# A change to a kernel

A Trainium2 kernel in raw Bass. Each change is traced through the code before it is run; then its result is given, and at the end why.

## The inputs

From the reference program:

~~~python
kernel_name = 'mk_macaron_d1_jaxref_r8_12f43a'
~~~

The reference program's inputs, by name, type and shape:

~~~text
L0_attn_x: float32 [8, 1024, 128]
L0_attn_w_q: float32 [128, 128]
L0_attn_w_k: float32 [128, 128]
L0_attn_w_v: float32 [128, 128]
L0_ffn_input_ids: int32 [2, 64]
L0_ffn_gate_w: float32 [16, 128]
L0_ffn_gate_b: float32 [16]
L0_ffn_w13: float32 [16, 128, 128]
L0_ffn_w2: float32 [16, 128, 64]
L0_ffn_w13_s: float32 [128, 128]
L0_ffn_w2_s: float32 [128, 64]
~~~

## The kernel

This version passes the check below. Parts that the changes do not touch are left out, as marked.

~~~python
from contextlib import ExitStack
import numpy as np
import concourse.bass as bass
from concourse import mybir
P = 128
B, M, D = 8, 1024, 128
INTER, NEXP, TOPK = 64, 16, 4
ROUTE_SCALE = 2.5
EPS = 1e-5
TILE = 512
NB = TILE // P
TILES = B * M // TILE
PAIRS = NEXP * INTER // P
UNITS = PAIRS + 1
QB = M // P
SCORE_SCALE = float(1.0 / np.sqrt(np.float32(D)))
MASKED = -3.0e38
SENTINEL, TAKEN = -3.0e38, 3.0e38
TINY = 1.0e-30
ROUTE = 15
PT_CHUNKS = 12
F32 = mybir.dt.float32
F32R = mybir.dt.float32r
ALU = mybir.AluOpType
ACT = mybir.ActivationFunctionType
AX_X = mybir.AxisListType.X
G_BANK, U_BANK, YT_BANK, CT_BANK, Y_BANK, T_BANK = (0, 1), (2, 3), 4, 5, 6, 7
PT_BANK, O_BANK, M_BANK = 4, 6, (5, 7)
STEP_ITEMS = [[("xnT", 0), ("xnT", 1)], [("qkv", 0), ("qkv", 1), ("qkv", 2)], [("qkv", 3), ("qkT", 0), ("qkv", 4)],
              [("qkv", 5), ("qkT", 1)], [("qkv", 6), ("qkv", 7)], [("qkT", 2)], [("qkT", 3)], []]
ITEMS = [item for step in STEP_ITEMS for item in step]
ROPE_BUFS = 4
EARLY = 2
COMB_LOADS = 2
def macaron(nc, x, w13T, w2T, wqkvT, gwT, gate_b, ident_d, mask_d, cos_d, sin_d, comb_d, out):
    x_v = x.rearrange("b (n p) d -> p (b n) d", p=P)
    out_v = out.rearrange("b (n p) d -> p (b n) d", p=P)
    with ExitStack() as ctx:
        def sb(name, shape, dt=F32):
            return ctx.enter_context(nc.sbuf_tensor(name, shape, dt))
        def sem(name):
            return ctx.enter_context(nc.semaphore(name))
        bank = ctx.enter_context(nc.psum_tensor("bank", [P, 8, 512], F32))
        X = sb("X", [P, (B + 1) * QB, D])
        ident = sb("ident", [P, P])
        w13_h = sb("w13_h", [P, UNITS * 2 - 1, P], F32R)
        w13_l = sb("w13_l", [P, UNITS * 2 - 1, P], F32R)
        w2_h = sb("w2_h", [P, UNITS, D], F32R)
        w2_l = sb("w2_l", [P, UNITS, D], F32R)
        wqkv_h = sb("wqkv_h", [P, 3 * D], F32R)
        wqkv_l = sb("wqkv_l", [P, 3 * D], F32R)
        gw_f = sb("gw_f", [P, NEXP])
        gw_hl = sb("gw_hl", [P, 2 * NEXP], F32R)
        gb = sb("gb", [P, NEXP])
        mask = sb("mask", [P, P], F32R)
        ident_r = sb("ident_r", [P, P], F32R)
        cos = sb("cos", [P, QB, 2, D])
        sin = sb("sin", [P, QB, 2, D])
        neg_half = sb("neg_half", [P, QB])
        stats = sb("stats", [P, QB, 6])
        mv = sb("mv", [P, QB, 2])
        var_eps = sb("var_eps", [P, QB])
        rstd = sb("rstd", [P, QB])
        xn = sb("xn", [P, QB, D])
        xh = [sb(f"xh{q}", [P, TILE], F32R) for q in range(2)]
        xl = [sb(f"xl{q}", [P, TILE], F32R) for q in range(2)]
        logit0 = sb("logit0", [P, NB, NEXP])
        near0 = sb("near0", [P, NB, NEXP])
        logit = sb("logit", [P, NB, NEXP])
        gsilu = sb("gsilu", [P, NB, NEXP])
        rlogit = sb("rlogit", [P, NB, NEXP])
        score = sb("score", [P, NB, NEXP])
        biased = sb("biased", [P, NB, NEXP + TOPK])
        top8 = sb("top8", [P, NB, 8])
        take = sb("take", [P, NB, 8])
        marked = sb("marked", [P, NB, NEXP + TOPK])
        chosen = sb("chosen", [P, NB, NEXP])
        wsel = sb("wsel", [P, NB, NEXP])
        wsum = sb("wsum", [P, NB])
        rsum = sb("rsum", [P, NB])
        comb = sb("comb", [P, NB, NEXP])
        combT = [sb(f"combT{q}", [NEXP, TILE]) for q in range(2)]
        h_h = [sb(f"h_h{k}", [P, TILE], F32R) for k in range(3)]
        h_l = [sb(f"h_l{k}", [P, TILE], F32R) for k in range(3)]
        qkv_both = sb("qkv_both", [P, 2, QB, 3 * D])
        qkv = [qkv_both[:, p, :, :] for p in range(2)]
        rope_c = [sb(f"rope_c{p}", [P, 2, D]) for p in range(ROPE_BUFS)]
        rope_s = [sb(f"rope_s{p}", [P, 2, D]) for p in range(ROPE_BUFS)]
        rot = [sb(f"rot{p}", [P, 2, D]) for p in range(ROPE_BUFS)]
        qkT = [sb(f"qkT{p}", [P, 2, 2, M], F32R) for p in range(2)]
        qkT_h = [qkT[p][:, 0, :, :] for p in range(2)]
        qkT_l = [qkT[p][:, 1, :, :] for p in range(2)]
        negmax = [sb(f"negmax{p}", [P, 1]) for p in range(2)]
        rowsum = [sb(f"rowsum{p}", [P, QB]) for p in range(2)]
        rrow = [sb(f"rrow{p}", [P, QB]) for p in range(2)]
        prob = [sb(f"prob{p}", [P, M]) for p in range(2)]
        probT = [sb(f"probT{p}", [P, QB, P]) for p in range(2)]
        comb_b = [qkT[q][:].bitcast(F32).rearrange("p a w m -> p (a w m)").rearrange("p (j t) -> p j t", t=TILE)
                  for q in range(2)]
        silu = [prob[q][:, 0:TILE] for q in range(2)]
        weighted = [prob[q][:, TILE:2 * TILE] for q in range(2)]
        h = [probT[q][:, 0:NB, :].rearrange("p a c -> p (a c)") for q in range(2)]
        yT = probT[0][:, NB:2 * NB, :].rearrange("p a c -> p (a c)")
        staged = qkv_both[:].rearrange("p a n d -> p (a n d)").rearrange("p (n c) -> p n c", c=P)
        parts, at = {}, 0
# ... lines 106 to 135 left out
        route_step = sem("route_step")
        combT_ready = sem("combT_ready")
        combT_done = sem("combT_done")
        gate_ready = sem("gate_ready")
        comb_written = sem("comb_written")
# ... lines 141 to 147 left out
        down_done = sem("down_done")
        yT_done = sem("yT_done")
        y_ready = sem("y_ready")
        x_done = sem("x_done")
# ... lines 152 to 176 left out
        early = slice(0, 2 * EARLY), slice(2 * EARLY, 2 * UNITS - 1)
        def wait(eng, s, n):
            if not isinstance(n, int) or n > 0:
                eng.wait_ge(s, n)
        def tile_blocks(T):
            return bass.ds(NB * T, NB)
        def ln_count(T):
            return T + 1 + ln_count.phase
        def ffn_phase(base):
            ln_count.phase = base // TILES
        block = ctx.enter_context(nc.Block())
        @block.sync
        def _(sp):
            def load(dst, src, s):
                sp.dma_start(dst, src).then_inc(s, 16)
            load(X[:, 0:NB, :], x_v[:, 0:NB, :], x_loaded[0])
            load(ident[:], ident_d, gate_loaded)
            load(gw_f[:], gwT, gate_loaded)
            load(gb[:], gate_b, gate_loaded)
# ... lines 196 to 200 left out
            def comb_rows(T, q):
                sp.wait_ge(combT_done, T + 1)
                sp.dma_start(comb_d[q], combT[q][:]).then_inc(comb_written, 16)
                sp.wait_ge(comb_written, 16 * (T + 1))
                src = comb_d[q].rearrange("(j a) t -> a j t", a=2)
                n = PAIRS // COMB_LOADS
                for g in range(COMB_LOADS):
                    for a in range(2):
                        sp.dma_start(comb_b[q][a * INTER:(a + 1) * INTER, n * g:n * (g + 1), :],
                                     src[a:a + 1, n * g:n * (g + 1), :].to_broadcast([INTER, n, TILE])
                                     ).then_inc(comb_loaded[g], 16)
            def store(t):
                sp.wait_ge(x_done, TILES + 1 + t)
                sp.dma_start(out_v[:, tile_blocks(t), :], X[:, tile_blocks(t), :]).then_inc(stored, 16)
            def ffn(base, stores):
                comb_rows(base, 0)
                if stores:
                    sp.wait_ge(scores_ready, B * QB)
                else:
                    load(wqkv_f, wqkvT, attn_loaded)
                    load(mask_f, mask_d, attn_loaded)
                    load(cos[:], cos_d, attn_loaded)
                    load(sin[:], sin_d, attn_loaded)
                comb_rows(base + 1, 1)
                with sp.Fori(0, TILES // 2 - 1) as k:
                    for q in range(2):
                        comb_rows(base + 2 * k + 2 + q, q)
                        if stores:
                            store(2 * k + q)
                if stores:
                    store(TILES - 2)
                    store(TILES - 1)
# ... lines 233 to 237 left out
        def _(pool):
# ... lines 239 to 243 left out
            def low_half(lo, f, hi, done):
                nc.gpsimd.tensor_tensor(lo, f, hi.bitcast(F32), ALU.subtract).then_inc(done, 1)
            def ffn_rstd(T):
                pool.wait_ge(var_done, ln_count(T))
                nc.gpsimd.tensor_tensor(rstd[:, 0:NB], var_eps[:, 0:NB], neg_half[:, 0:NB],
                                        ALU.pow).then_inc(rstd_done, 1)
            def ffn_tile(T, q, last):
                for j in range(UNITS):
                    g, k = (q + j) % 2, j % 3
                    if j == 0:
                        wait(pool, h_lo_done, UNITS * T)
                    elif j == PAIRS:
                        pool.wait_ge(h_lo_done, UNITS * T + j)
                    pool.wait_ge(h_hi_done, UNITS * T + j + 1)
                    if j < PAIRS:
                        low_half(h_l[k][:], h[g], h_h[k][:], h_lo_done)
                    else:
                        low_half(h_h[k][INTER:P, :], h[g][0:INTER, :], h_h[k][0:INTER, :], h_lo_done)
                    if j == 5 and not last:
                        ffn_rstd(T + 2)
            def ffn(base):
                ffn_phase(base)
                ffn_rstd(base)
                ffn_rstd(base + 1)
                if base == 0:
                    pool.wait_ge(w13_hi[1], 1)
                    low_half(w13_l[:, early[1], :], w13_f[:, early[1], :], w13_h[:, early[1], :], w13_split[1])
                    pool.wait_ge(w2_hi, 1)
                    low_half(w2_l[:], w2_f, w2_h[:], w2_split)
                ffn_tile(base, 0, False)
                if base == 0:
                    pool.wait_ge(h_lo_done, UNITS)
                    pool.wait_ge(wqkv_hi, 1)
                    low_half(wqkv_l[:], wqkv_f, wqkv_h[:], wqkv_split)
                with pool.Fori(0, TILES // 2 - 1) as k:
                    ffn_tile(base + 2 * k + 1, 1, False)
                    ffn_tile(base + 2 * k + 2, 0, False)
                ffn_tile(base + TILES - 1, 1, True)
                pool.wait_ge(h_lo_done, UNITS * (base + TILES))
            def attn_rstd(b):
                pool.wait_ge(a_var_done, b + 1)
                nc.gpsimd.tensor_tensor(rstd[:], var_eps[:], neg_half[:], ALU.pow).then_inc(a_rstd_done, 1)
            def rope(b, p, n):
                s = n % ROPE_BUFS
                pool.wait_ge(qkv_done, QB * b + n + 1)
                src = qkv[p][:, n, 0:2 * D].rearrange("p (w i e) -> p w i e", w=2, e=2)[:, :, :, ::-1]
                nc.gpsimd.tensor_tensor(rope_s[s][:].rearrange("p w (i e) -> p w i e", e=2), src,
                                        sin[:, n, :, :].rearrange("p w (i e) -> p w i e", e=2),
                                        ALU.mult).then_inc(rope_s_done, 1)
                pool.wait_ge(rope_s_done, QB * b + n + 1)
                pool.wait_ge(rope_c_done, QB * b + n + 1)
                wait(pool, qkT_ready, QB // 2 * b + (n - ROPE_BUFS) // 2 + 1)
                nc.gpsimd.tensor_tensor(rot[s][:], rope_c[s][:], rope_s[s][:], ALU.add).then_inc(rot_done, 1)
            def attn_prep(b, p):
                for n in range(QB):
                    rope(b, p, n)
                attn_rstd(b + 1)
            ffn(0)
            pool.wait_ge(attn_loaded, 16 * 4)
            attn_rstd(0)
            attn_prep(0, 0)
            with pool.Fori(0, B // 2 - 1) as k:
                attn_prep(2 * k + 1, 1)
                attn_prep(2 * k + 2, 0)
            attn_prep(B - 1, 1)
            ffn(TILES)
        @block.scalar
        def _(act):
            def copy(dst, src):
                return nc.scalar.activation(dst, src, ACT.Copy)
            def ffn_xh(T, q):
                act.wait_ge(xnT_ready, T + 1)
                copy(xh[q][:], bank[:, T_BANK, :]).then_inc(xh_done, 1)
            def ffn_gsilu(T):
                act.wait_ge(route_step, ROUTE * T + 4)
                nc.scalar.activation(gsilu[:], logit[:], ACT.Silu).then_inc(gsilu_done, 1)
            def ffn_combT(T, q):
                act.wait_ge(combT_ready, T + 1)
                wait(act, comb_written, 16 * (T - 1))
                copy(combT[q][:], bank[0:NEXP, CT_BANK, :]).then_inc(combT_done, 1)
            def ffn_silu(T, q, j):
                g = (q + j) % 2
                rows = P if j < PAIRS else INTER
                act.wait_ge(gate_ready, UNITS * T + j + 1)
                if j >= 2:
                    act.wait_ge(weighted_done, PAIRS * T + j - 1)
                elif j == 1:
                    wait(act, h_done, UNITS * T)
                else:
                    wait(act, weighted_done, PAIRS * T)
                nc.scalar.activation(silu[g][0:rows, :], bank[0:rows, G_BANK[g], :], ACT.Silu).then_inc(silu_done, 1)
            def ffn_h_hi(T, q, j):
                rows = P if j < PAIRS else INTER
                act.wait_ge(h_done, UNITS * T + j + 1)
                wait(act, down_done, UNITS * T + j - 2)
                copy(h_h[j % 3][0:rows, :], h[(q + j) % 2][0:rows, :]).then_inc(h_hi_done, 1)
            def ffn_yT(T):
                act.wait_ge(down_done, UNITS * (T + 1))
                wait(act, y_ready, T)
                copy(yT, bank[:, Y_BANK, :]).then_inc(yT_done, 1)
            def ffn_tile(T, q, first, last, start):
                if not last:
                    ffn_xh(T + 1, 1 - q)
                for j in range(UNITS):
                    if j == 6 and not last:
                        ffn_combT(T + 1, 1 - q)
                    ffn_silu(T, q, j)
                    if j >= 1:
                        ffn_h_hi(T, q, j - 1)
                    elif not first:
                        ffn_h_hi(T - 1, 1 - q, UNITS - 1)
                    if j == 2:
                        if not first:
                            ffn_yT(T - 1)
                        if not last:
                            ffn_gsilu(T + 1)
            def ffn(base):
                start = base == 0
                if start:
                    act.wait_ge(gate_loaded, 16 * 3)
                    copy(gw_hl[:, 0:NEXP], gw_f[:]).then_inc(gw_hi, 1)
                    act.wait_ge(w13_loaded[0], 16)
                    copy(w13_h[:, early[0], :], w13_f[:, early[0], :]).then_inc(w13_hi[0], 1)
                ffn_xh(base, 0)
                if start:
                    act.wait_ge(w13_loaded[1], 16)
                    copy(w13_h[:, early[1], :], w13_f[:, early[1], :]).then_inc(w13_hi[1], 1)
                ffn_gsilu(base)
                if start:
                    act.wait_ge(w2_loaded, 16)
                    copy(w2_h[:], w2_f).then_inc(w2_hi, 1)
                ffn_combT(base, 0)
                ffn_tile(base, 0, True, False, start)
                if start:
                    act.wait_ge(attn_loaded, 16 * 4)
                    copy(wqkv_h[:], wqkv_f).then_inc(wqkv_hi, 1)
                    copy(mask[:], mask_f).then_inc(consts_rounded, 1)
                    copy(ident_r[:], ident[:]).then_inc(consts_rounded, 1)
                with act.Fori(0, TILES // 2 - 1) as k:
                    ffn_tile(base + 2 * k + 1, 1, False, False, False)
                    ffn_tile(base + 2 * k + 2, 0, False, False, False)
                T = base + TILES - 1
                ffn_tile(T, 1, False, True, False)
                ffn_h_hi(T, 1, UNITS - 1)
                ffn_yT(T)
            def attn_item(item, b, p):
                kind, n = item
                m = M_BANK[ITEMS.index(item) % 2]
                if kind == "xnT":
                    act.wait_ge(a_xnT_ready, 2 * b + n + 1)
                    copy(xh[n][:], bank[:, m, :]).then_inc(a_xh_done, 1)
                elif kind == "qkv":
                    act.wait_ge(qkv_ready, QB * b + n + 1)
                    copy(qkv[p][:, n, :], bank[:, m, 0:3 * D]).then_inc(qkv_done, 1)
                else:
                    act.wait_ge(qkT_ready, QB // 2 * b + n + 1)
                    copy(qkT_h[p][:, :, 2 * P * n:2 * P * (n + 1)],
                         bank[:, m, :].rearrange("p (w c) -> p w c", w=2)).then_inc(qkT_h_done, 1)
            def attn_exp(b, p, i):
                s, w = i % 2, (i + 1) * P
                act.wait_ge(negmax_done, QB * b + i + 1)
                if i >= 2:
                    act.wait_ge(probT_ready, PT_CHUNKS * b + chunk_index(i - 2, 1) + 1)
                else:
                    wait(act, probT_ready, PT_CHUNKS * (b - 1) + chunk_index(QB - 2 + i, 1) + 1)
                nc.scalar.activation(prob[s][:, 0:w],
                                     bank[:, 2 * s:2 * s + 2, :].rearrange("p a c -> p (a c)")[:, 0:w],
                                     ACT.Exp, bias=negmax[s][:],
                                     accum_out=rowsum[p][:, i:i + 1]).then_inc(exp_done, 1)
            def attn_probT(b, i, c):
                s, m = i % 2, chunk_index(i, c)
                blocks = min(4, i + 1 - 4 * c)
                act.wait_ge(probT_ready, PT_CHUNKS * b + m + 1)
                if c == 0 and i >= 2:
                    act.wait_ge(pv_ready, QB * b + i - 1)
                elif c == 0:
                    wait(act, pv_ready, QB * (b - 1) + QB - 1 + i)
                copy(probT[s][:, 4 * c:4 * c + blocks, :].rearrange("p a c -> p (a c)"),
                     bank[:, PT_BANK, 0:blocks * P]).then_inc(probT_done, 1)
            def attn_batch(b, p, last):
                for i in range(QB):
                    items = [] if last else STEP_ITEMS[i]
                    attn_probT(b, i, 0)
                    for item in items[:1]:
                        attn_item(item, b + 1, 1 - p)
                    if i >= 4:
                        attn_probT(b, i, 1)
                    if i + 1 < QB:
                        attn_exp(b, p, i + 1)
                    elif not last:
                        attn_exp(b + 1, 1 - p, 0)
                    for item in items[1:]:
                        attn_item(item, b + 1, 1 - p)
            ffn(0)
            for item in ITEMS:
                attn_item(item, 0, 0)
            attn_exp(0, 0, 0)
            attn_batch(0, 0, False)
            with act.Fori(0, B // 2 - 1) as k:
                attn_batch(2 * k + 1, 1, False)
                attn_batch(2 * k + 2, 0, False)
            attn_batch(B - 1, 1, True)
            ffn(TILES)
        @block.vector
        def _(dve):
            def low_half(lo, f, hi, done):
                nc.vector.tensor_tensor(lo, f, hi.bitcast(F32), ALU.subtract).then_inc(done, 1)
            def ln_stats(blocks, first_block, done, at=0):
                for n in range(blocks):
                    ins = nc.vector.bn_stats(stats[:, at + n, :], X[:, bass.ds(first_block + n, 1), :].rearrange("p a d -> p (a d)"))
                ins.then_inc(done, 1)
            def ln_mean_var(blocks, count, mv_sem, var_sem):
                for n in range(blocks):
                    ins = nc.vector.bn_aggr(mv[:, n, :], stats[:, n, :])
                ins.then_inc(mv_sem, 1)
                dve.wait_ge(mv_sem, count)
                nc.vector.tensor_scalar_add(var_eps[:, 0:blocks], mv[:, 0:blocks, 1], EPS).then_inc(var_sem, 1)
            def ln_apply(blocks, first_block, done, at=0):
                for n in range(at, at + blocks):
                    ins = nc.vector.tensor_scalar(xn[:, n, :], X[:, bass.ds(first_block + n - at, 1), :].rearrange("p a d -> p (a d)"),
                                                  mv[:, n, 0:1], rstd[:, n:n + 1], ALU.subtract, ALU.mult)
                ins.then_inc(done, 1)
            def ffn_xl(T, q):
                dve.wait_ge(xh_done, T + 1)
                nc.vector.tensor_tensor(xl[q][:], bank[:, T_BANK, :], xh[q][:].bitcast(F32),
                                        ALU.subtract).then_inc(xl_done, 1)
            def ffn_logit(T):
                r = ROUTE * T
                dve.wait_ge(logits_ready, T + 1)
                nc.vector.reduce_sum(logit0[:], bank[:, T_BANK, 0:NB * 2 * NEXP].rearrange("p (n a e) -> p n e a", n=NB, a=2),
                                     AX_X).then_inc(route_step, 1)
                dve.wait_ge(route_step, r + 1)
                nc.vector.tensor_scalar(near0[:], logit0[:], -TINY, TINY, ALU.max, ALU.min).then_inc(route_step, 1)
                dve.wait_ge(route_step, r + 2)
                nc.vector.tensor_tensor(near0[:], near0[:], logit0[:], ALU.is_equal).then_inc(route_step, 1)
                dve.wait_ge(route_step, r + 3)
                nc.vector.scalar_tensor_tensor(logit[:], near0[:], 2 * TINY, logit0[:], ALU.mult, ALU.add).then_inc(route_step, 1)
            def ffn_recip(T):
                dve.wait_ge(route_step, ROUTE * T + 4)
                nc.vector.reciprocal(rlogit[:], logit[:]).then_inc(route_step, 1)
            def ffn_score(T):
                r = ROUTE * T
                dve.wait_ge(gsilu_done, T + 1)
                dve.wait_ge(route_step, r + 5)
                nc.vector.tensor_tensor(score[:], gsilu[:], rlogit[:], ALU.mult).then_inc(route_step, 1)
                dve.wait_ge(route_step, r + 6)
                nc.vector.tensor_tensor(biased[:, :, 0:NEXP], score[:],
                                        gb[:].rearrange("p (a e) -> p a e", a=1).to_broadcast([P, NB, NEXP]),
                                        ALU.add).then_inc(route_step, 1)
            def ffn_biased(T):
                dve.wait_ge(route_step, ROUTE * T + 7)
            def ffn_max(T):
                for n in range(NB):
                    ins = nc.vector.max(top8[:, n, :], biased[:, n, 0:NEXP])
                ins.then_inc(route_step, 1)
            def ffn_top(T):
                dve.wait_ge(route_step, ROUTE * T + 8)
                nc.vector.tensor_copy(take[:, :, 0:TOPK], top8[:, :, 0:TOPK]).then_inc(route_step, 1)
            def ffn_take(T):
                dve.wait_ge(route_step, ROUTE * T + 9)
            def ffn_mark(T):
                for n in range(NB):
                    ins = nc.vector.match_replace(marked[:, n, :], take[:, n, :], biased[:, n, :], TAKEN)
                ins.then_inc(route_step, 1)
            def ffn_comb(T):
                r = ROUTE * T
                dve.wait_ge(route_step, r + 10)
                nc.vector.tensor_tensor(chosen[:], marked[:, :, 0:NEXP], biased[:, :, 0:NEXP],
# ... lines 512 to 518 left out
                dve.wait_ge(route_step, r + 14)
                wait(dve, combT_ready, T)
                nc.vector.scalar_tensor_tensor(comb[:], wsel[:], ROUTE_SCALE,
                                               rsum[:].rearrange("p (n e) -> p n e", e=1).to_broadcast([P, NB, NEXP]),
                                               ALU.mult, ALU.mult).then_inc(route_step, 1)
            def ffn_weighted(T, q, j):
                dve.wait_ge(silu_done, UNITS * T + j + 1)
                dve.wait_ge(comb_loaded[j * COMB_LOADS // PAIRS], 32 * (T + 1))
                nc.vector.tensor_tensor(weighted[j % 2], silu[(q + j) % 2], comb_b[q][:, j, :], ALU.mult).then_inc(weighted_done, 1)
            def ffn_h(T, q, j):
                g = (q + j) % 2
                wait(dve, h_lo_done, UNITS * T + j - 1)
                if j < PAIRS:
                    dve.wait_ge(weighted_done, PAIRS * T + j + 1)
                    dve.wait_ge(up_ready, PAIRS * T + j + 1)
                    nc.vector.tensor_tensor(h[g], weighted[j % 2], bank[:, U_BANK[j % 2], :], ALU.mult).then_inc(h_done, 1)
                else:
                    dve.wait_ge(silu_done, UNITS * T + j + 1)
                    nc.vector.tensor_tensor(h[g][0:INTER, :], silu[g][0:INTER, :], bank[INTER:P, G_BANK[g], :],
                                            ALU.mult).then_inc(h_done, 1)
            def ffn_stats(T, Tx):
                ln_stats(NB, NB * Tx, stats_done)
            def ffn_mean_var(T):
                ln_mean_var(NB, ln_count(T), mv_done, var_done)
            def ffn_xn(T, Tx):
                dve.wait_ge(rstd_done, ln_count(T))
                wait(dve, xnT_ready, T)
                ln_apply(NB, NB * Tx, xn_done)
            def residual(T, Tx):
                dve.wait_ge(y_ready, T + 1)
                xt = X[:, tile_blocks(Tx), :]
                nc.vector.scalar_tensor_tensor(xt, bank[:, YT_BANK, :].rearrange("p (n d) -> p n d", n=NB), 0.5, xt,
                                               ALU.mult, ALU.add).then_inc(x_done, 1)
            def ffn_tile(T, Tx, q, first, last):
                for j in range(UNITS):
                    if not last:
                        if j == 3:
                            ffn_biased(T + 1)
                        elif j == 4:
                            ffn_take(T + 1)
                        elif j == 6:
                            dve.wait_ge(stats_done, ln_count(T + 2))
                    if j < PAIRS:
                        ffn_weighted(T, q, j)
                    if not last:
                        if j == 2:
                            ffn_recip(T + 1)
                        elif j == 3:
                            ffn_max(T + 1)
                        elif j == 4:
                            ffn_mark(T + 1)
                    ffn_h(T, q, j)
                    if not last:
                        if j == 0:
                            ffn_xl(T + 1, 1 - q)
                        elif j == 1:
                            ffn_logit(T + 1)
                        elif j == 2:
                            ffn_score(T + 1)
                        elif j == 3:
                            ffn_top(T + 1)
                        elif j == 4:
                            ffn_comb(T + 1)
                        elif j == 5:
                            ffn_stats(T + 2, Tx + 2)
                        elif j == 6:
                            ffn_mean_var(T + 2)
                        elif j == 7:
                            ffn_xn(T + 2, Tx + 2)
                    if j == 6 and not first:
                        residual(T - 1, Tx - 1)
            def ffn(base):
                ffn_phase(base)
                start = base == 0
                if start:
                    dve.wait_ge(x_loaded[0], 16)
                ffn_stats(base, 0)
                dve.wait_ge(stats_done, ln_count(base))
                ffn_mean_var(base)
                if start:
                    dve.wait_ge(gw_hi, 1)
                    low_half(gw_hl[:, NEXP:2 * NEXP], gw_f[:], gw_hl[:, 0:NEXP], gw_split)
                ffn_xn(base, 0)
                if start:
                    dve.wait_ge(w13_hi[0], 1)
                    low_half(w13_l[:, early[0], :], w13_f[:, early[0], :], w13_h[:, early[0], :], w13_split[0])
                ffn_xl(base, 0)
                if start:
                    dve.wait_ge(x_loaded[1], 16)
                ffn_stats(base + 1, 1)
                ffn_logit(base)
                dve.wait_ge(stats_done, ln_count(base + 1))
                ffn_recip(base)
                ffn_mean_var(base + 1)
                if start:
                    dve.wait_ge(consts_set, 4)
                ffn_score(base)
                ffn_xn(base + 1, 1)
                ffn_biased(base)
                ffn_max(base)
                ffn_top(base)
                ffn_take(base)
                ffn_mark(base)
                ffn_comb(base)
                ffn_tile(base, 0, 0, True, False)
                if start:
                    dve.wait_ge(x_loaded[2], 16)
                with dve.Fori(0, TILES // 2 - 1) as k:
                    ffn_tile(base + 2 * k + 1, 2 * k + 1, 1, False, False)
                    ffn_tile(base + 2 * k + 2, 2 * k + 2, 0, False, False)
                ffn_tile(base + TILES - 1, TILES - 1, 1, False, True)
                residual(base + TILES - 1, TILES - 1)
            def attn_item(item, b, p):
                kind, n = item
                m = M_BANK[ITEMS.index(item) % 2]
                if kind == "xnT":
                    dve.wait_ge(a_xh_done, 2 * b + n + 1)
                    nc.vector.tensor_tensor(xl[n][:], bank[:, m, :], xh[n][:].bitcast(F32),
                                            ALU.subtract).then_inc(a_xl_done, 1)
                elif kind == "qkv":
                    s = n % ROPE_BUFS
                    dve.wait_ge(qkv_done, QB * b + n + 1)
                    wait(dve, rot_done, QB * b + n - ROPE_BUFS + 1)
                    nc.vector.tensor_tensor(rope_c[s][:], qkv[p][:, n, 0:2 * D].rearrange("p (w d) -> p w d", w=2),
                                            cos[:, n, :, :], ALU.mult).then_inc(rope_c_done, 1)
                else:
                    dve.wait_ge(qkT_h_done, QB // 2 * b + n + 1)
                    cols = slice(2 * P * n, 2 * P * (n + 1))
                    nc.vector.tensor_tensor(qkT_l[p][:, :, cols], bank[:, m, :].rearrange("p (w c) -> p w c", w=2),
                                            qkT_h[p][:, :, cols].bitcast(F32), ALU.subtract).then_inc(qkT_l_done, 1)
            def attn_max(b, i):
                s, w = i % 2, (i + 1) * P
                wait(dve, exp_done, QB * b + i - 1)
                dve.wait_ge(scores_ready, QB * b + i + 1)
                nc.vector.reduce_max(negmax[s][:], bank[:, 2 * s:2 * s + 2, :].rearrange("p a c -> p (a c)")[:, 0:w],
                                     AX_X, negate=True).then_inc(negmax_done, 1)
            def attn_rrow(b, p, i):
                dve.wait_ge(exp_done, QB * b + i + 1)
                nc.vector.reciprocal(rrow[p][:, i:i + 1], rowsum[p][:, i:i + 1]).then_inc(rrow_done, 1)
            def attn_residual(b, p, i):
                dve.wait_ge(rrow_done, QB * b + i + 1)
                dve.wait_ge(pv_ready, QB * b + i + 1)
                xb = X[:, bass.ds(QB * b + i, 1), :].rearrange("p a d -> p (a d)")
                nc.vector.scalar_tensor_tensor(xb, bank[:, O_BANK, 0:D], rrow[p][:, i:i + 1], xb,
                                               ALU.mult, ALU.add).then_inc(attn_done, 1)
            def attn_stats(b):
                dve.wait_ge(a_stats_done, 2 * b + 2)
            def attn_ln(b, part):
                if part < 2:
                    ln_stats(NB, QB * b + NB * part, a_stats_done, NB * part)
                elif part == 2:
                    ln_mean_var(QB, b + 1, a_mv_done, a_var_done)
                else:
                    half = part - 3
                    dve.wait_ge(a_rstd_done, b + 1)
                    wait(dve, a_xnT_ready, 2 * (b - 1) + half + 1)
                    ln_apply(NB, QB * b + NB * half, a_xn_done, NB * half)
            def attn_batch(b, p, first, last):
                for i in range(QB):
                    if i >= 1:
                        attn_residual(b, p, i - 1)
                    elif not first:
                        attn_residual(b - 1, 1 - p, QB - 1)
                    if i == 5 and not last:
                        attn_stats(b + 2)
                    if i + 1 < QB:
                        attn_max(b, i + 1)
                    elif not last:
                        attn_max(b + 1, 0)
                    attn_rrow(b, p, i)
                    if not last:
                        for item in STEP_ITEMS[i]:
                            attn_item(item, b + 1, 1 - p)
                        if i >= 3:
                            attn_ln(b + 2, i - 3)
            ffn(0)
            dve.wait_ge(attn_loaded, 16 * 4)
            dve.wait_ge(x_done, TILES)
            def attn_row_ln(b):
                for part in range(5):
                    if part == 2:
                        attn_stats(b)
                    attn_ln(b, part)
            attn_row_ln(0)
            for item in ITEMS:
                attn_item(item, 0, 0)
            attn_row_ln(1)
            attn_max(0, 0)
            attn_batch(0, 0, True, False)
            with dve.Fori(0, B // 2 - 1) as k:
                attn_batch(2 * k + 1, 1, False, False)
                attn_batch(2 * k + 2, 0, False, False)
            attn_batch(B - 1, 1, False, True)
            attn_residual(B - 1, 1, QB - 1)
            dve.wait_ge(attn_done, B * QB)
            ffn(TILES)
        @block.tensor
        def _(pe):
            def mm(dst, lhsT, rhs, start, stop):
                return nc.tensor.matmul(dst, lhsT, rhs, start=start, stop=stop)
            def mm3(dst, lh, ll, rh, rl, start=True, stop=True):
                mm(dst, lh, rh, start, False)
                mm(dst, lh, rl, False, False)
                return mm(dst, ll, rh, False, stop)
            def ffn_xnT(T):
                pe.wait_ge(xn_done, ln_count(T))
                wait(pe, route_step, ROUTE * (T - 1) + 1)
                for n in range(NB):
                    ins = nc.tensor.transpose(bank[:, T_BANK, n * P:(n + 1) * P], xn[:, n, :], ident[:])
                ins.then_inc(xnT_ready, 1)
            def ffn_logits(T, q):
                pe.wait_ge(xl_done, T + 1)
                for n in range(NB):
                    blk, at = slice(n * P, (n + 1) * P), 2 * NEXP * n
                    mm(bank[:, T_BANK, at:at + 2 * NEXP], xh[q][:, blk], gw_hl[:], True, False)
                    ins = mm(bank[:, T_BANK, at:at + NEXP], xl[q][:, blk], gw_hl[:, 0:NEXP], False, True)
                ins.then_inc(logits_ready, 1)
            def ffn_combT(T):
                pe.wait_ge(route_step, ROUTE * (T + 1))
                wait(pe, combT_done, T)
                for n in range(NB):
                    ins = nc.tensor.transpose(bank[0:NEXP, CT_BANK, n * P:(n + 1) * P], comb[:, n, :], ident[:])
                ins.then_inc(combT_ready, 1)
            def ffn_y(T):
                pe.wait_ge(yT_done, T + 1)
                wait(pe, x_done, T)
                for n in range(NB):
                    ins = nc.tensor.transpose(bank[:, YT_BANK, n * P:(n + 1) * P], yT[:, n * P:(n + 1) * P], ident[:])
                ins.then_inc(y_ready, 1)
            def ffn_up(T, q, j):
                g, c = (q + j) % 2, j % 2
                if j == 1:
                    wait(pe, h_done, UNITS * T)
                else:
                    wait(pe, silu_done, UNITS * T + j - 1)
                mm3(bank[:, G_BANK[g], :], w13_h[:, 2 * j, :], w13_l[:, 2 * j, :], xh[q][:], xl[q][:]).then_inc(gate_ready, 1)
                if j < PAIRS:
                    if j >= 2:
                        pe.wait_ge(h_done, UNITS * T + j - 1)
                    else:
                        wait(pe, h_done, UNITS * (T - 1) + PAIRS - 1 + j)
                    mm3(bank[:, U_BANK[c], :], w13_h[:, 2 * j + 1, :], w13_l[:, 2 * j + 1, :],
                        xh[q][:], xl[q][:]).then_inc(up_ready, 1)
            def ffn_down(T, j):
                pe.wait_ge(h_lo_done, UNITS * T + j + 1)
                if j == 0:
                    wait(pe, yT_done, T)
                Y, k = bank[:, Y_BANK, :], j % 3
                if j < PAIRS:
                    mm(Y, w2_h[:, j, :], h_h[k][:], j == 0, False)
                    mm(Y, w2_l[:, j, :], h_h[k][:], False, False)
                    ins = mm(Y, w2_h[:, j, :], h_l[k][:], False, False)
                else:
                    mm(Y, w2_h[:, j, :], h_h[k][:], False, False)
                    ins = mm(Y, w2_l[:, j, :], h_h[k][:], False, True)
                ins.then_inc(down_done, 1)
            def ffn_tile(T, q, first, last, start):
                if not last:
                    ffn_xnT(T + 1)
                for j in range(UNITS):
                    if start and j == EARLY:
                        pe.wait_ge(w13_split[1], 1)
                        pe.wait_ge(w2_split, 1)
                    ffn_up(T, q, j)
                    if first and j == 0:
                        ffn_combT(T)
                    if j >= 2:
                        ffn_down(T, j - 2)
                    elif not first:
                        ffn_down(T - 1, UNITS - 2 + j)
                    if j == 1 and not last:
                        ffn_logits(T + 1, 1 - q)
                    if j == 3 and not first:
                        ffn_y(T - 1)
                    if j == 5 and not last:
                        ffn_combT(T + 1)
            def ffn(base):
                ffn_phase(base)
                start = base == 0
                if start:
                    pe.wait_ge(gate_loaded, 16 * 3)
                ffn_xnT(base)
                if start:
                    pe.wait_ge(gw_split, 1)
                ffn_logits(base, 0)
                if start:
                    pe.wait_ge(w13_split[0], 1)
                ffn_tile(base, 0, True, False, start)
                with pe.Fori(0, TILES // 2 - 1) as k:
                    ffn_tile(base + 2 * k + 1, 1, False, False, False)
                    ffn_tile(base + 2 * k + 2, 0, False, False, False)
                T = base + TILES - 1
                ffn_tile(T, 1, False, True, False)
                ffn_down(T, UNITS - 2)
                ffn_down(T, UNITS - 1)
                ffn_y(T)
            def attn_item(item, b, p):
                kind, n = item
                at = ITEMS.index(item)
                m = M_BANK[at % 2]
                kind2, n2 = ITEMS[at - 2]
                if at < 2:
                    wait(pe, qkT_l_done, QB // 2 * (b - 1) + n2 + 1)
                elif kind2 == "xnT":
                    pe.wait_ge(a_xl_done, 2 * b + n2 + 1)
                elif kind2 == "qkv":
                    pe.wait_ge(qkv_done, QB * b + n2 + 1)
                else:
                    pe.wait_ge(qkT_l_done, QB // 2 * b + n2 + 1)
                if kind == "xnT":
                    pe.wait_ge(a_xn_done, 2 * b + n + 1)
                    for a in range(NB):
                        ins = nc.tensor.transpose(bank[:, m, a * P:(a + 1) * P], xn[:, NB * n + a, :], ident[:])
                    ins.then_inc(a_xnT_ready, 1)
                elif kind == "qkv":
                    a, blk = n // NB, slice(n % NB * P, (n % NB + 1) * P)
                    pe.wait_ge(a_xl_done, 2 * b + a + 1)
                    mm3(bank[:, m, 0:3 * D], xh[a][:, blk], xl[a][:, blk], wqkv_h[:], wqkv_l[:]).then_inc(qkv_ready, 1)
                else:
                    pe.wait_ge(rot_done, QB * b + 2 * n + 2)
                    for a in range(2):
                        for w in range(2):
                            c = w * 2 * P + a * P
                            ins = nc.tensor.transpose(bank[:, m, c:c + P], rot[(2 * n + a) % ROPE_BUFS][:, w, :], ident[:])
                    ins.then_inc(qkT_ready, 1)
            def attn_scores(b, p, i):
                s = i % 2
                pe.wait_ge(qkT_l_done, QB // 2 * b + i // 2 + 1)
                wait(pe, exp_done, QB * b + i - 1)
                qs = slice(i * P, (i + 1) * P)
                for c in range(1 + i // 4):
                    k0, k1 = 512 * c, min(512 * (c + 1), (i + 1) * P)
                    dst = bank[:, 2 * s + c, 0:k1 - k0]
                    diag = c == i // 4
                    ins = mm3(dst, qkT_h[p][:, 0, qs], qkT_l[p][:, 0, qs], qkT_h[p][:, 1, k0:k1], qkT_l[p][:, 1, k0:k1],
                              True, not diag)
                    if diag:
                        ins = mm(bank[:, 2 * s + c, k1 - k0 - P:k1 - k0], ident_r[:], mask[:], False, True)
                ins.then_inc(scores_ready, 1)
            def attn_probT(b, i, c):
                s, m = i % 2, chunk_index(i, c)
                if c == 0:
                    pe.wait_ge(exp_done, QB * b + i + 1)
                wait(pe, probT_done, PT_CHUNKS * b + m)
                blocks = min(4, i + 1 - 4 * c)
                for a in range(blocks):
                    k0 = (4 * c + a) * P
                    ins = nc.tensor.transpose(bank[:, PT_BANK, a * P:(a + 1) * P], prob[s][:, k0:k0 + P], ident[:])
                ins.then_inc(probT_ready, 1)
            def attn_pv(b, p, i):
                s = i % 2
                wait(pe, attn_done, QB * b + i)
                for kb in range(i + 1):
                    if kb % 4 == 0:
                        pe.wait_ge(probT_done, PT_CHUNKS * b + chunk_index(i, kb // 4) + 1)
                    ins = mm(bank[:, O_BANK, 0:D], probT[s][:, kb, :], qkv[p][:, kb, 2 * D:3 * D], kb == 0, kb == i)
                ins.then_inc(pv_ready, 1)
            def attn_batch(b, p, last):
                for i in range(QB):
                    if i + 1 < QB:
                        attn_scores(b, p, i + 1)
                    elif not last:
                        attn_scores(b + 1, 1 - p, 0)
                    items = [] if last else STEP_ITEMS[i]
                    attn_probT(b, i, 0)
                    for item in items[:1]:
# ... lines 885 to 904 left out
def chunk_index(i, c):
    c = min(c, i // 4)
    return i if i < 4 else 4 + 2 * (i - 4) + c
def rope_tables():
    f = np.float32
    i = np.arange(D // 2, dtype=f)
    theta = np.power(f(10000.0), (f(-2.0) * (i - f(1.0)) / f(D)).astype(f)).astype(f)
    ang = (np.arange(M, dtype=f)[:, None] * theta[None, :]).astype(f).astype(np.float64)
    c = np.repeat(np.cos(ang).astype(f), 2, axis=1)
    s = np.repeat(np.sin(ang).astype(f), 2, axis=1)
    s[:, 1::2] *= -1
    scale = np.array([SCORE_SCALE, 1.0])[:, None]
    return [(t.reshape(QB, P, 1, D).astype(np.float64) * scale).astype(f).transpose(1, 0, 2, 3) for t in (c, s)]
def kernel(**inputs):
# ... lines 919 to 930 left out
    arrays = {
        "x": a["L0_attn_x"], "w13T": w13T, "w2T": w2T, "wqkvT": wqkvT, "gwT": a["L0_ffn_gate_w"].T,
        "gate_b": np.tile(a["L0_ffn_gate_b"].reshape(1, NEXP), (P, 1)),
        "ident": np.eye(P, dtype=np.float32), "mask": mask, "cos": cos, "sin": sin,
    }
    arrays = {f"in_{k}": np.ascontiguousarray(v) for k, v in arrays.items()}
    nc = bacc.Bacc("TRN2", target_bir_lowering=False, num_devices=1)
    args = [nc.dram_tensor(k, v.shape, mybir.dt.from_np(v.dtype), kind="ExternalInput").ap() for k, v in arrays.items()]
    args.append(nc.dram_tensor("comb_rows", (2, NEXP, TILE), F32, kind="Internal").ap())
    args.append(nc.dram_tensor("out_x", (B, M, D), F32, kind="ExternalOutput").ap())
# ... lines 941 to 944 left out
~~~

## The check

Each version is built for the chip and then run in the instruction-level simulator with its race detector on. The run must end, and the outputs must be finite and agree with the reference within bounds. A version can fail by a data race, a semaphore race, a deadlock, NaN or inf, wrong values, a read of memory that it has not written, or a refusal by the build. The simulator fills memory that was never written with NaN and refuses most reads of bytes that still belong to an earlier tile.

## Change 1, to the kernel above

~~~diff
--- before.py
+++ after.py
@@ -24,12 +24,13 @@
 ALU = mybir.AluOpType
 ACT = mybir.ActivationFunctionType
 AX_X = mybir.AxisListType.X
-G_BANK, U_BANK, YT_BANK, CT_BANK, Y_BANK, T_BANK = (0, 1), (2, 3), 4, 5, 6, 7
+G_BANK, U_BANK, YT_BANK, Y_BANK, T_BANK = (0, 1), (2, 3), 4, (5, 6), 7
 PT_BANK, O_BANK, M_BANK = 4, 6, (5, 7)
 STEP_ITEMS = [[("xnT", 0), ("xnT", 1)], [("qkv", 0), ("qkv", 1), ("qkv", 2)], [("qkv", 3), ("qkT", 0), ("qkv", 4)],
               [("qkv", 5), ("qkT", 1)], [("qkv", 6), ("qkv", 7)], [("qkT", 2)], [("qkT", 3)], []]
 ITEMS = [item for step in STEP_ITEMS for item in step]
 ROPE_BUFS = 4
+LAG = 3
 EARLY = 2
 COMB_LOADS = 2
 def macaron(nc, x, w13T, w2T, wqkvT, gwT, gate_b, ident_d, mask_d, cos_d, sin_d, comb_d, out):
@@ -320,7 +321,7 @@
             def ffn_combT(T, q):
                 act.wait_ge(combT_ready, T + 1)
                 wait(act, comb_written, 16 * (T - 1))
-                copy(combT[q][:], bank[0:NEXP, CT_BANK, :]).then_inc(combT_done, 1)
+                copy(combT[q][:], bank[0:NEXP, T_BANK, :]).then_inc(combT_done, 1)
             def ffn_silu(T, q, j):
                 g = (q + j) % 2
                 rows = P if j < PAIRS else INTER
@@ -337,10 +338,10 @@
                 act.wait_ge(h_done, UNITS * T + j + 1)
                 wait(act, down_done, UNITS * T + j - 2)
                 copy(h_h[j % 3][0:rows, :], h[(q + j) % 2][0:rows, :]).then_inc(h_hi_done, 1)
-            def ffn_yT(T):
+            def ffn_yT(T, q):
                 act.wait_ge(down_done, UNITS * (T + 1))
                 wait(act, y_ready, T)
-                copy(yT, bank[:, Y_BANK, :]).then_inc(yT_done, 1)
+                copy(yT, bank[:, Y_BANK[q], :]).then_inc(yT_done, 1)
             def ffn_tile(T, q, first, last, start):
                 if not last:
                     ffn_xh(T + 1, 1 - q)
@@ -352,11 +353,10 @@
                         ffn_h_hi(T, q, j - 1)
                     elif not first:
                         ffn_h_hi(T - 1, 1 - q, UNITS - 1)
-                    if j == 2:
-                        if not first:
-                            ffn_yT(T - 1)
-                        if not last:
-                            ffn_gsilu(T + 1)
+                    if j == 2 and not last:
+                        ffn_gsilu(T + 1)
+                    if j == LAG and not first:
+                        ffn_yT(T - 1, 1 - q)
             def ffn(base):
                 start = base == 0
                 if start:
@@ -385,7 +385,7 @@
                 T = base + TILES - 1
                 ffn_tile(T, 1, False, True, False)
                 ffn_h_hi(T, 1, UNITS - 1)
-                ffn_yT(T)
+                ffn_yT(T, 1)
             def attn_item(item, b, p):
                 kind, n = item
                 m = M_BANK[ITEMS.index(item) % 2]
@@ -722,7 +722,7 @@
                 return mm(dst, ll, rh, False, stop)
             def ffn_xnT(T):
                 pe.wait_ge(xn_done, ln_count(T))
-                wait(pe, route_step, ROUTE * (T - 1) + 1)
+                wait(pe, combT_done, T)
                 for n in range(NB):
                     ins = nc.tensor.transpose(bank[:, T_BANK, n * P:(n + 1) * P], xn[:, n, :], ident[:])
                 ins.then_inc(xnT_ready, 1)
@@ -735,9 +735,8 @@
                 ins.then_inc(logits_ready, 1)
             def ffn_combT(T):
                 pe.wait_ge(route_step, ROUTE * (T + 1))
-                wait(pe, combT_done, T)
                 for n in range(NB):
-                    ins = nc.tensor.transpose(bank[0:NEXP, CT_BANK, n * P:(n + 1) * P], comb[:, n, :], ident[:])
+                    ins = nc.tensor.transpose(bank[0:NEXP, T_BANK, n * P:(n + 1) * P], comb[:, n, :], ident[:])
                 ins.then_inc(combT_ready, 1)
             def ffn_y(T):
                 pe.wait_ge(yT_done, T + 1)
@@ -759,11 +758,11 @@
                         wait(pe, h_done, UNITS * (T - 1) + PAIRS - 1 + j)
                     mm3(bank[:, U_BANK[c], :], w13_h[:, 2 * j + 1, :], w13_l[:, 2 * j + 1, :],
                         xh[q][:], xl[q][:]).then_inc(up_ready, 1)
-            def ffn_down(T, j):
+            def ffn_down(T, q, j):
                 pe.wait_ge(h_lo_done, UNITS * T + j + 1)
                 if j == 0:
-                    wait(pe, yT_done, T)
-                Y, k = bank[:, Y_BANK, :], j % 3
+                    wait(pe, yT_done, T - 1)
+                Y, k = bank[:, Y_BANK[q], :], j % 3
                 if j < PAIRS:
                     mm(Y, w2_h[:, j, :], h_h[k][:], j == 0, False)
                     mm(Y, w2_l[:, j, :], h_h[k][:], False, False)
@@ -782,13 +781,13 @@
                     ffn_up(T, q, j)
                     if first and j == 0:
                         ffn_combT(T)
-                    if j >= 2:
-                        ffn_down(T, j - 2)
+                    if j >= LAG:
+                        ffn_down(T, q, j - LAG)
                     elif not first:
-                        ffn_down(T - 1, UNITS - 2 + j)
+                        ffn_down(T - 1, 1 - q, UNITS - LAG + j)
                     if j == 1 and not last:
                         ffn_logits(T + 1, 1 - q)
-                    if j == 3 and not first:
+                    if j == 4 and not first:
                         ffn_y(T - 1)
                     if j == 5 and not last:
                         ffn_combT(T + 1)
@@ -809,8 +808,8 @@
                     ffn_tile(base + 2 * k + 2, 0, False, False, False)
                 T = base + TILES - 1
                 ffn_tile(T, 1, False, True, False)
-                ffn_down(T, UNITS - 2)
-                ffn_down(T, UNITS - 1)
+                for j in range(UNITS - LAG, UNITS):
+                    ffn_down(T, 1, j)
                 ffn_y(T)
             def attn_item(item, b, p):
                 kind, n = item
~~~

### Trace

1. The diff, in order.
   - Constants: `CT_BANK` goes, `Y_BANK` becomes `(5, 6)`, `T_BANK` stays 7, and `LAG = 3` is new.
   - ACT `ffn_combT`: reads bank 7 in place of bank 5.
   - ACT `ffn_yT(T, q)`: reads `Y_BANK[q]`.
   - ACT `ffn_tile`: `ffn_gsilu(T + 1)` stays at j == 2, and `ffn_yT(T - 1, 1 - q)` moves to j == 3.
   - ACT `ffn` tail: `ffn_yT(T, 1)`.
   - PE `ffn_xnT`: the wait on `route_step` is replaced by `wait(pe, combT_done, T)`.
   - PE `ffn_combT`: loses `wait(pe, combT_done, T)` and writes bank 7.
   - PE `ffn_down(T, q, j)`: bank by q, first wait `yT_done` at `T - 1`.
   - PE `ffn_tile`: downs lag by 3, and `ffn_y(T - 1)` moves to j == 4.
   - PE tail: downs 6, 7 and 8 in a loop.

2. Constants. PAIRS = 16 * 64 / 128 = 8, UNITS = 9, TILES = 8192 / 512 = 16. The second half starts at base 16, so q equals T mod 2 in both halves.

3. Names. `CT_BANK` was used in ACT and PE `ffn_combT`, and both now say `T_BANK`. `Y_BANK` was used in `ffn_yT` and `ffn_down`, and both now index it with q. The callers `ffn_down(T - 1, 1 - q, ...)`, `ffn_down(T, q, ...)`, `ffn_down(T, 1, j)` and `ffn_yT(T, 1)` match the new signatures. Each output remains [P, 512] fp32, one bank, which is legal for PE.

4. Does the longer lag overrun the three `h_h` buffers? `ffn_h_hi(T, q, j)` waits `down_done` at `UNITS * T + j - 2`, so unit j overwrites slot j % 3 only after the down of unit j - 3. At ACT j = 4, `ffn_h_hi(T, q, 3)` needs 9T + 1, the down of unit 0, which PE issues in its j = 3. That down waits `h_lo_done` 9T + 1, from an `h_hi` issued at ACT j = 1. Across tiles 9 % 3 = 0, so `h_hi(T, 0)` at ACT j = 1 needs 9T - 2, the down of unit 6 of T - 1, issued at PE j = 0. `h_l` is written only after `h_hi_done` of its own unit, so it inherits this order. No cycle and no overrun appear here.

5. Do the two Y banks hold? `ffn_down(T, q, 0)` starts bank 5 or 6 and waits `yT_done` at T - 1, meaning `ffn_yT(T - 2)`, the previous reader of that same bank. For T = 0 and 1 the counts are -1 and 0, so there is no wait and none is needed in the first half. ACT `ffn_yT(T - 1)` at j = 3 waits `down_done` 9T. PE issues the last down of T - 1 at j = 2, with up(3) afterwards, so `silu(3)` before it on ACT does not block it. `ffn_y(T - 1)` at PE j = 4 waits `yT_done` T, raised at ACT j = 3, whose `silu(3)` needs only up(3). The residual at DVE j = 6 waits `y_ready` T. These close in steady state.

6. Bank 7 now serves four stages: xnT, logits, combT, then the next xnT. In a middle tile, say T = 5, the PE order is `ffn_xnT(6)`, `ffn_logits(6)` at j = 1, `ffn_combT(6)` at j = 5. `ffn_combT(6)` waits `route_step` 15 * 7 = 105, which comes after the `reduce_sum` that reads the logits. `ffn_xnT(7)` at the start of tile 6 waits `combT_done` 7, raised by ACT `ffn_combT(6)` at j = 6 of tile 5. That works when combT for T + 1 is issued one tile earlier.

7. The first tile differs: is `combT(0)` issued before `ffn_xnT(1)` needs it? PE `ffn(0)` goes:
   - `ffn_xnT(base)`: T = 0, `wait(pe, combT_done, 0)`. The helper skips a count of 0, so nothing is waited.
   - `ffn_logits(base, 0)`.
   - `pe.wait_ge(w13_split[0], 1)`.
   - `ffn_tile(base, 0, True, False, start)`.

   Its first statement is `if not last: ffn_xnT(T + 1)`, that is `ffn_xnT(1)`, which emits `wait_ge(combT_done, 1)`. Only afterwards comes the loop, with `if first and j == 0: ffn_combT(T)`, the transpose for tile 0.

8. Who can raise `combT_done` to 1? The printed incrementer is ACT: `copy(combT[q][:], bank[0:NEXP, T_BANK, :]).then_inc(combT_done, 1)`. It follows `act.wait_ge(combT_ready, T + 1)`, with count 1 for T = 0. `combT_ready` is raised by PE `ffn_combT` alone, at `ins.then_inc(combT_ready, 1)`. For tile 0 that call stands behind the blocked `wait_ge(combT_done, 1)` in PE's own stream. PE waits on ACT and ACT waits on PE: a cycle of two.

9. Did the earlier code have that cycle? Its wait in `ffn_xnT(1)` was `route_step` at 15 * 0 + 1 = 1, from DVE `ffn_logit(0)`, which needs only `logits_ready` 1, already issued. The new count is what closes the cycle.

10. Could a reordering save it? The Trainium skill's tensor engine page says PE only pulls LDWEIGHTS ahead of in-flight matmuls and matmuls stay in program order, so a transpose behind the wait does not run first. Lines 885 to 904 are left out, but the printed `ffn` and `ffn_tile` fix the order within the first half.

11. The others then stop too: SP in `comb_rows(0, 0)` at `combT_done` 1, DVE in `ffn_weighted(0, 0, 0)` at `comb_loaded`, Pool at `h_hi_done`.

12. Anything earlier? Before the block, bank 7 is used only by xnT(0), its ACT copy, the xl read, the logits and the `reduce_sum`, ordered by `xnT_ready`, `xh_done`, `xl_done` and `logits_ready`. Banks 5 and 6 are untouched. No race or illegal operand precedes it.

13. Weighing: the ring of three and the paired Y banks trace clean, while the first-tile cycle of step 8 is certain on every schedule. The forecast is a deadlock in tile 0 of the first FFN.

Verdict before the run: it deadlocks (chance of passing: 2 in 100).

### Result

The version deadlocked.

~~~text
DeadlockException: Deadlock detected!
simulate(): machine quiescent with 54 timeline(s) still parked — deadlock:
  core 0 I-2101: parked on SemWait { wait: SyncWait { sync_type: semaphore, id: 138, ant_name: Some("silu_done"), wait_mode: sem_ge_imm, wait_value: Some(1), wait_reg: None }, receive_overhead_ns: 11 }
  core 0 I-212: parked on SemWait { wait: SyncWait { sync_type: semaphore, id: 141, ant_name: Some("h_hi_done"), wait_mode: sem_ge_imm, wait_value: Some(1), wait_reg: None }, receive_overhead_ns: 35 }
  core 0 I-4403: parked on SemWait { wait: SyncWait { sync_type: semaphore, id: 132, ant_name: Some("combT_done"), wait_mode: sem_ge_imm, wait_value: Some(1), wait_reg: None }, receive_overhead_ns: 29 }
[cut]
~~~

## Trying a fix

Step 8 found this cycle: the message's I-4403 waits for combT_done at 1, and silu_done 1 and h_hi_done 1 starve behind it; the rest is cut. Tile base's combT transpose must precede ffn_xnT(base + 1), so it belongs in PE ffn after ffn_logits(base, 0).

~~~diff
--- before.py
+++ after.py
@@ -780,6 +780,4 @@
                         pe.wait_ge(w2_split, 1)
                     ffn_up(T, q, j)
-                    if first and j == 0:
-                        ffn_combT(T)
                     if j >= LAG:
                         ffn_down(T, q, j - LAG)
@@ -801,4 +799,5 @@
                     pe.wait_ge(gw_split, 1)
                 ffn_logits(base, 0)
+                ffn_combT(base)
                 if start:
                     pe.wait_ge(w13_split[0], 1)
~~~

DVE reaches route_step 15 for tile 0 before its ffn_tile, and ACT reaches ffn_combT(base, 0) before it needs xnT of the next tile, so both can serve the moved call. The same holds at base 16. The new risk is a second fault, in the shared bank 7 or the lag of 3. The counts of downs, yT and combT trace in order, including the handover of banks 5 and 6 to attention, so a pass is likely. Chance of passing: 90 in 100.

The patched version passed the check.

The run confirms that the moved transpose ends the deadlock in the simulator; the patched version was not run on a chip. It cures the fault and keeps the lag of 3 and both Y banks. It gives up any overlap of `ffn_up(base, 0, 0)` with the wait for tile base's routing. The call could also stand under `if first:` ahead of `ffn_xnT(T + 1)` in `ffn_tile`.

## Why change 1 failed

The rule comes from the code: a wait cannot be met when the only increment that meets it depends on an instruction behind that wait in the same engine's stream.

Before change 1 `combT` had bank 5 to itself within the FFN, so for bank 7 `ffn_xnT(1)` had to wait only for the `reduce_sum` that empties it of the logits, and the transpose of tile 0 could follow it.

A chip would hang too: the streams hold the cycle, and the Trainium skill keeps matmuls in program order (not run).

The trace in hindsight. The forecast was right. Steps 7 and 8 decided it. Four side remarks are false.
Step 3: "Each output remains [P, 512] fp32". The transposes of `ffn_combT` write `bank[0:NEXP, T_BANK, ...]`, which is 16 partitions; the output still lies in one bank.
Step 11: "DVE in `ffn_weighted(0, 0, 0)` at `comb_loaded`". Its first wait is `silu_done` 1, unmet because `ffn_silu` follows ScalarE's blocked `ffn_combT(0, 0)`; the message lists that wait.
Step 5: "needs only up(3)". `ffn_silu` at j = 3 also waits `weighted_done` at 8T + 2.
Step 5: "so there is no wait" for T = 1. That tile is in the `Fori`, so the count is no plain integer and a wait for 0 is emitted, met at once.
The patched version settles the doubts of steps 4 to 6 in the simulator. The calls of the tensor engine's and SP's `ffn` are in left-out lines; the order inside both functions is printed.

To carry over. When a changed wait makes one engine's stage depend on a semaphore raised further down a chain, check the peeled first tile: every instruction of the waiting engine on which that raise depends must come before the wait in its stream.
